# A change to a kernel

A Trainium2 kernel in raw Bass. Each change is traced through the code before it is run; then its result is given, and at the end why.

## The inputs

The reference program's inputs, by name, type and shape:

~~~text
x: float32 [8, 128, 128]
ctx_1024: float32 [8, 128, 128]
mask_Bx1xSxS2_if1: int32 [8, 1, 128, 128]
mask_BxSx1_ff1: float32 [8, 128, 1]
L0_xattn_Wv: float32 [128, 128]
L0_xattn_bv: float32 [128]
L0_xattn_Wk: float32 [128, 128]
L0_xattn_bk: float32 [128]
L0_xattn_Wq: float32 [128, 128]
L0_xattn_bq: float32 [128]
L0_xattn_Wo: float32 [128, 128]
L0_xattn_bo: float32 [128]
L0_xattn_rel_emb: float32 [128, 128]
L0_ffn_clip_x: float32 [1]
L0_ffn_clip_down: float32 [1]
L0_ffn_w_gate: float32 [352, 128]
L0_ffn_w_up: float32 [352, 128]
L0_ffn_w_down: float32 [128, 352]
L1_xattn_wq_w: float32 [128, 128]
L1_xattn_wq_b: float32 [128]
L1_xattn_wk_w: float32 [128, 128]
L1_xattn_wk_b: float32 [128]
L1_xattn_wv_w: float32 [128, 128]
L1_xattn_wv_b: float32 [128]
L1_xattn_wo_w: float32 [128, 128]
L1_xattn_wo_b: float32 [128]
L1_ffn_wqkv: float32 [2, 128, 1536]
L1_ffn_q_scale: float32 [2, 64]
L1_ffn_k_scale: float32 [2, 64]
L1_ffn_wo: float32 [2, 512, 128]
L1_ffn_ln_g: float32 [2, 128]
L1_ffn_ln_b: float32 [2, 128]
L1_ffn_w1: float32 [2, 128, 682]
L1_ffn_b1: float32 [2, 682]
L1_ffn_w2: float32 [2, 341, 128]
L1_ffn_b2: float32 [2, 128]
~~~

## The kernel

This version passes the check below. Parts that the changes do not touch are left out, as marked.

~~~python
from contextlib import ExitStack
import numpy as np
import concourse.bass as bass
from concourse import mybir
F32 = mybir.dt.float32
BF16 = mybir.dt.bfloat16
I32 = mybir.dt.int32
ALU = mybir.AluOpType
ACT = mybir.ActivationFunctionType
AX = mybir.AxisListType
P = 128
NB = 8
T = NB * P
H, D = 16, 8
G, HG = 2, 8
LH, LD = 8, 64
# ... lines 17 to 20 left out
QC = 8
# ... lines 22 to 28 left out
SOFT = 1.0 / float(np.sqrt(np.float32(D)))
C_IDENT, C_SHIFT, C_BAND, C_ROWMASK, C_ROT, C_END = 0, 128, 256, 384, 392, 392 + 256
A_WQ, A_WK, A_WV, A_WO, A_BV, A_BO, A_BQK, A_REL, A_AM, A_END = 0, 256, 512, 640, 768, 896, 1024, 1028, 1028 + 512, 1548
B_WQ, B_WK, B_WV, B_WO, B_BV, B_BO, B_BQK, B_END = 0, 128, 256, 384, 512, 640, 768, 770
Q_WG, Q_WU, Q_WD, Q_CLIP, Q_END = 0, 384, 768, 1120, 1122
# ... lines 34 to 40 left out
        at = np.clip(np.clip(np.arange(256) - 127, -64, 64) + 64, 0, 127)
# ... lines 42 to 47 left out
def constants():
# ... lines 49 to 60 left out
    scale = np.concatenate([base[None] ** power[:, None]] * 2, 1).astype(np.float32)
# ... lines 62 to 66 left out
def build(nc, x_d, ctxT_d, maskT_d, const_d, l0_d, ffn0_d, l1_d, f_d, out_d):
    with ExitStack() as stack:
# ... lines 69 to 71 left out
        def sem(name):
            if name not in sems:
                sems[name] = stack.enter_context(nc.semaphore(name))
            return sems[name]
        X = sb("X", [NB, P])
        Z = sb("Z", [NB, P])
        Y = sb("Y", [NB, P])
# ... lines 79 to 81 left out
        w_x = sb("w_x", [A_END])
        w_f0 = sb("w_f0", [Q_END])
        w_f = sb("w_f", [2, F_END])
        ident = const[:, C_IDENT:C_IDENT + P]
# ... lines 86 to 105 left out
        O = sb("O", [NB, P])
        OT = sb("OT", [NB, P])
# ... lines 108 to 117 left out
        w_x1 = w_f0[:, 0:B_END]
# ... lines 119 to 155 left out
        S1 = view(big, 0, 2, T)
        P1 = view(big, 2048, 2, T)
# ... lines 158 to 167 left out
        VL = view(blkf, 9216, 3, LH, LD + 1)
        LO = view(blkf, 10776, 2, 512)
        LOT = full[:, 0, 0:512].rearrange("p (a b) -> p a b", a=4)
        hT = full[:, 1, :].rearrange("p (n t) -> p n t", n=NB)
        ps = stack.enter_context(nc.psum_tensor("ps", [P, 8, 512], F32))
        block = stack.enter_context(nc.Block())
        @block.sync
        def _(sp):
            sp.dma_start(X[:, :, :], x_d).then_inc(sem("x_in"), 16)
            sp.dma_start(const[:, :], const_d).then_inc(sem("const_in"), 16)
            sp.dma_start(ctxT[:, :], ctxT_d).then_inc(sem("ctx_in"), 16)
            sp.dma_start(w_x[:, :], l0_d).then_inc(sem("l0_in"), 16)
            sp.dma_start(maskT, maskT_d).then_inc(sem("mask_in"), 16)
            sp.dma_start(w_f0[:, :], ffn0_d).then_inc(sem("ffn0_in"), 16)
            sp.dma_start(w_f[:, 0, :], f_d[0]).then_inc(sem("f_in"), 16)
            sp.dma_start(w_f[:, 1, :], f_d[1]).then_inc(sem("f_in"), 16)
            sp.wait_ge(sem("wq"), 7)
            sp.dma_start(w_x1, l1_d).then_inc(sem("l1_in"), 16)
            for h in range(2):
                sp.wait_ge(sem("result"), h + 1)
                sp.dma_start(out_d[:, 4 * h:4 * h + 4, :], Z[:, 4 * h:4 * h + 4, :]).then_inc(sem("stored"), 16)
            sp.wait_ge(sem("stored"), 32)
        @block.tensor
        def _(pe):
            mm, tr = nc.tensor.matmul, nc.tensor.transpose
            def add(out, l, r, start=False):
                return mm(out, l, r, start=start, stop=False, skip_group_check=True)
            def transpose_norm(k):
                for n in range(NB):
                    pe.wait_ge(sem("y"), NB * k + n + 1)
                    i = tr(ps[:, 6 + n // 4, (n % 4) * P:(n % 4 + 1) * P], Y[:, n, :], ident)
                    if n % 4 == 3:
                        i.then_inc(sem("yT_ps"), 1)
            def project(wx, w, src, g, which):
                for c in range(2):
                    i = mm(ps[:, 2 * which + c, :], wx[:, w + P * g:w + P * (g + 1)],
                           src[:, 512 * c:512 * (c + 1)], start=True, stop=True)
                i.then_inc(sem("proj_ps"), 1)
            def values(a):
                for n in range(NB):
# ... lines 208 to 227 stand in the diff
            pe.wait_ge(sem("const_in"), 16)
            transpose_norm(0)
            pe.wait_ge(sem("yT"), 2)
            project(w_x, A_WQ, YT, 0, 1)
            project(w_x, A_WK, ctxT, 1, 2)
            pe.wait_ge(sem("proj"), 2)
            project(w_x, A_WQ, YT, 1, 1)
            values(0)
            def score_chunk(c):
# ... lines 237 to 241 left out
                elif c == 2:
                    pe.wait_ge(sem("proj"), 4)
                elif c == NCH:
# ... lines 245 to 272 left out
            def weigh_values(w, n):
# ... lines 274 to 276 left out
                if n % 4 == 0 and w == 2:
                    pe.wait_ge(sem("o_norm"), n // 4 + 1)
# ... lines 279 to 282 left out
                for h in range(HG):
                    i = mm(o[:, n % 4, h, :], pt[:, h, n, q:q + 64], V[:, n, HG * g + h, :],
                           start=(n % 4 == 0 and h == 0), stop=True, skip_group_check=True)
# ... lines 286 to 289 left out
            for c in range(G * NCH + NB + 2):
                if c < G * NCH:
                    score_chunk(c)
                if 1 <= c <= G * NCH:
                    turn_chunk(c - 1)
                if 2 <= c < G * NCH + 2:
# ... lines 296 to 302 stand in the diff
            pe.wait_ge(sem("proj"), 5)
            for m in range(2):
                for t, r in enumerate(FT0):
                    pe.wait_ge(sem("wq"), 3 * m + t + 1)
                    if m == 0 and t == 0:
                        pe.wait_ge(sem("res_added"), 2)
                    i = tr(ps[:, m, 64 * t:64 * t + r // 2].bitcast(BF16),
# ... lines 310 to 312 left out
            for t, r in enumerate(FT0):
                i = tr(ps[0:r, 2, 64 * t:64 * (t + 1)].bitcast(BF16),
                       wd_i[:, P * t:P * t + r], ident_b[:, :])
            i.then_inc(sem("wqT_ps"), 1)
            mm(ps[:, 3, 0:P], wsc[:, 6:7].to_broadcast([P, P]), ident, start=True, stop=True).then_inc(sem("sdrow_ps"), 1)
            transpose_norm(1)
            def spread_max(k):
                pe.wait_ge(sem("pmax"), k + 1)
                tr(ps[0:1, 5, 0:P], pmax[:, k:k + 1], ident).then_inc(sem("pmaxT"), 1)
                pe.wait_ge(sem("gmax"), k + 1)
                mm(ps[:, 5, P:P + 1], ones[0:1, :], gmax[0:1, k:k + 1], start=True, stop=True).then_inc(sem("spread"), 1)
# ... lines 324 to 350 left out
            def scores1(n):
                if n == 0:
                    pe.wait_ge(sem("proj"), 6)
                    pe.wait_ge(sem("key_blocks"), 1)
                else:
                    pe.wait_ge(sem("less_max"), 2 * n)
                for c in range(2):
                    for g in range(G):
                        r = 64 * g
                        i = mm(ps[:, 2 * g + c, :].rearrange("p (h k) -> p h k", h=4),
                               full[r:r + 64, 2, P * n:P * (n + 1)], kblk[r:r + 64, 4 * c:4 * c + 4, n, :],
                               start=True, stop=True)
                        if c == 1:
                            i.then_inc(sem("scores1"), 1)
            def turn1(u):
                pe.wait_ge(sem("exp1"), u + 1)
                if u == 0:
                    pe.wait_ge(sem("v"), 2)
                for c in range(2):
                    if u >= 1:
                        pe.wait_ge(sem("pt1"), 2 * (u - 1) + c + 1)
                    for j in range(4):
                        i = tr(ps[:, 4 + c, P * j:P * (j + 1)], S1[:, u % 2, P * (4 * c + j):P * (4 * c + j + 1)], ident)
# ... lines 374 to 405 stand in the diff
                pe.wait_ge(sem("zT"), 2 * l + n // 4 + 1)
# ... lines 407 to 420 stand in the diff
                    pe.wait_ge(sem("kT"), b + n)
                for c in range(2):
                    for j in range(4):
                        i = tr(ps[:, 5 + c, P * j:P * (j + 1)], R[:, n % 2, P * (4 * c + j):P * (4 * c + j + 1)], ident)
                i.then_inc(sem("qkT_ps"), 1)
            def score(l, n):
# ... lines 427 to 430 left out
                for c in range(2):
                    add(ps[:, 3 + c, :], ident_b[:, :],
                        band_b[:, :].rearrange("p (o k) -> p o k", o=1).to_broadcast([P, 4, P]), start=True)
                for h in range(LH):
                    d, j = 64 * (h % 2), h // 2
                    i = add(ps[:, 3 + h % 2, P * j:P * (j + 1)], QT[d:d + 64, n % 2, j, :], KT[d:d + 64, n % 2, j, :])
                i.then_inc(sem("lscores"), 1)
            def shift(l, n):
                pe.wait_ge(sem("lmax"), NB * l + n + 1)
                for c in range(2):
                    i = add(ps[:, 3 + c, :], ident_b[:, :],
                            lneg[:, n % 2, 4 * c:4 * c + 4].rearrange("p (h o) -> p h o", o=1).to_broadcast([P, 4, P]))
                i.then_inc(sem("lshifted"), 1)
# ... lines 444 to 450 stand in the diff
                    i = tr(ps[:, 7, P * j:P * (j + 1)], LO[:, n % 2, P * j:P * (j + 1)], ident)
                i.then_inc(sem("loT_ps"), 1)
            def project_o(l, n):
                pe.wait_ge(sem("loT"), NB * l + n + 1)
                for j in range(4):
                    i = mm(ps[:, 7, 0:P], LOT[:, j, :], w_f[:, l, F_WO + P * j:F_WO + P * (j + 1)], start=(j == 0), stop=(j == 3))
                i.then_inc(sem("lwo_ps"), 1)
            def turn_p(l, n):
# ... lines 459 to 462 left out
                for c in range(2):
                    for j in range(4):
                        i = tr(ps[:, 5 + c, P * j:P * (j + 1)], S1[:, n % 2, P * (4 * c + j):P * (4 * c + j + 1)], ident)
                    i.then_inc(sem("pT_ps"), 1)
            def weigh(l, n):
                b = NB * l
                pe.wait_ge(sem("qkv_read"), b + n + 1)
                for h in range(LH):
# ... lines 471 to 473 left out
                    i = mm(ps[:, 5 + h // 4, 65 * (h % 4):65 * (h % 4 + 1)], P1[:, n % 2, P * h:P * (h + 1)],
# ... lines 475 to 481 stand in the diff
                    pe.wait_ge(sem("lexp"), NB * l + NB)
                mm(ps[:, 2 + h, 0:256].rearrange("p (n e) -> p n e", n=4), const[:, C_SHIFT:C_SHIFT + P],
                   Z[:, 4 * h:4 * h + 4, 64:128], start=True, stop=True).then_inc(sem("shift_ps"), 1)
            def turn_norm(l, h):
                for n in range(4 * h, 4 * h + 4):
                    pe.wait_ge(sem("y"), NB * (3 + l) + n + 1)
                    i = tr(ps[:, (2, 7)[h], (n % 4) * P:(n % 4 + 1) * P], Y[:, n, :], ident)
                i.then_inc(sem("yT_ps"), 1)
            unit_banks = ((0, 1), (3, 4), (0, 1), (3, 4), (5, 6), (3, 4))
            def hidden(l, u):
# ... lines 492 to 496 left out
                elif u == 1:
                    pe.wait_ge(sem("lexp"), NB * l + NB)
                elif u != 4:
                    pe.wait_ge(sem("ghid"), 6 * l + u - 1)
                elif l == 0:
                    pe.wait_ge(sem("zT"), 3)
                for m in range(2):
                    i = mm(ps[0:r, unit_banks[u][m], :], W[:, F_W1 + HID * m + P * t:F_W1 + HID * m + P * t + r],
                           YT[:, 512 * c:512 * (c + 1)], start=True, stop=True)
                i.then_inc(sem("w1_ps"), 1)
            def down(l, h):
                W = w_f[:, l, :]
                pe.wait_ge(sem("ghid"), 6 * l + 3 * h + 3)
                for n in range(4 * h, 4 * h + 4):
                    for t, r in enumerate(FT1):
                        i = mm(ps[:, (2, 7)[h], (n % 4) * P:(n % 4 + 1) * P], HG_[0:r, t, P * n:P * (n + 1)],
# ... lines 513 to 528 stand in the diff
                        qkv(l, n + 2)
                    if n + 1 < NB:
# ... lines 531 to 556 left out
                if l == 0:
                    qkv(1, 1)
                hidden(l, 5)
                down(l, 1)
                if l == 0:
                    turn_qk(1, 0)
                    turn_z(1, 1)
                    score(1, 0)
        @block.vector
        def _(dve):
# ... lines 567 to 569 left out
                i.then_inc(sem("dve_steps"), 1)
                done[0] += 1
# ... lines 572 to 577 stand in the diff
                for n in range(lo, hi):
# ... lines 579 to 584 stand in the diff
                for n in range(lo, hi):
                    v.tensor_scalar(dst[:, n, :], src[:, n, :], mv[:, n, 0:1], rstd[:, n:n + 1],
                                    ALU.subtract, ALU.mult).then_inc(sem(name), 1)
            def newton(x, r, tmp, out):
# ... lines 589 to 592 left out
                step(v.scalar_tensor_tensor(out, tmp[:, 1, :], 1.5, r, ALU.add, ALU.mult))
                settle()
            def split_stationary_step(f, A, B, C, k):
# ... lines 596 to 598 left out
                elif k == 1:
                    step(v.tensor_copy(one, left))
                elif k == 2:
# ... lines 602 to 630 left out
            def set_ring(c):
                g, q = c // NCH, (c % NCH) * QC
                for b in range(3):
                    src = (part, part1)[g][:, b, :].rearrange("p (n t o) -> p n t o", n=NB, o=1)[:, :, q:q + QC, :]
# ... lines 635 to 641 left out
            def take_values(a):
                dve.wait_ge(sem("v_ps"), a + 1)
                for c in range(2):
                    i = v.tensor_tensor(V[:, 4 * c:4 * c + 4, :, 0:D],
                                        ps[:, (6, 4)[a] + c, :].rearrange("p (n h d) -> p n h d", n=4, h=H),
                                        (w_x[:, A_BV:A_BV + P], w_x1[:, B_BV:B_BV + P])[a].rearrange("p (o h d) -> p o h d", o=1, h=H)
                                        .to_broadcast([P, 4, H, D]), ALU.add)
# ... lines 649 to 651 left out
            def divide(g, c):
# ... lines 653 to 657 left out
                step(v.tensor_tensor(r, r, w_x[:, A_AM + 4 * c:A_AM + 4 * c + 4].rearrange("p (n o) -> p n o", o=1)
                                     .to_broadcast([P, 4, HG]), ALU.mult))
                settle()
# ... lines 661 to 674 stand in the diff
                step(v.tensor_scalar(tmp, tmp, MAGIC - QMAX - 1.0, MAGIC + QMAX, ALU.max, ALU.min))
                settle()
                i = v.tensor_scalar(out, tmp, MAGIC, None, ALU.subtract)
                i.then_inc(sem(name), 1) if name else step(i)
            def quantise_weight(k):
# ... lines 680 to 682 left out
                src = w_f0[:, Q_WD:Q_WD + I0] if k == 6 else w_f0[0:r, Q_WG + P * k:Q_WG + P * (k + 1)]
# ... lines 684 to 686 left out
                step(v.tensor_reduce(sc, src, AX.X, ALU.max, apply_absolute_value=True))
# ... lines 688 to 714 left out
            for c in range(G * NCH):
# ... lines 716 to 720 left out
                v.tensor_reduce(mneg[:, c % 2, :], ps[:, 4 + c % 2, :].rearrange("p (j k) -> p j k", j=4),
                                AX.X, ALU.max).then_inc(sem("chunk_max"), 1)
                if c + RING - 1 < G * NCH:
# ... lines 724 to 737 left out
                    split_stationary_step(full[:, 1, :], stA[:, 1, :], stB[:, 1, :], T, c - 8)
                if 22 <= c < 29:
# ... lines 740 to 746 stand in the diff
            dve.wait_ge(sem("y"), 2 * NB)
            v.tensor_reduce(pmax[:, 0:1], Y[:, :, :], AX.XY, ALU.max, apply_absolute_value=True).then_inc(sem("pmax"), 1)
            settle()
            step(v.reciprocal(sig[:, :], sig[:, :]))
            def activation_scale(k):
                dve.wait_ge(sem("pmaxT"), k + 1)
                v.tensor_reduce(gmax[0:1, k:k + 1], ps[0:1, 5, 0:P], AX.X, ALU.max).then_inc(sem("gmax"), 1)
# ... lines 754 to 773 left out
            v.tensor_reduce(pmax[:, 1:2], hmax[:, :], AX.X, ALU.max).then_inc(sem("pmax"), 1)
# ... lines 775 to 786 left out
            for c in range(2):
# ... lines 788 to 790 left out
                x = X[:, 4 * c:4 * c + 4, :]
# ... lines 792 to 795 left out
                v.tensor_tensor(x, t, x, ALU.add).then_inc(sem("res_added"), 1)
            dve.wait_ge(sem("res_added"), 4)
            norm(2, X, Y, "y")
# ... lines 799 to 805 stand in the diff
                v.tensor_tensor(O[:, 2 * j:2 * j + 2, :].rearrange("p n (h d) -> p n h d", h=H), o[:, :, :, 0:D],
                                r.rearrange("p n (h o) -> p n h o", o=1).to_broadcast([P, 2, H, D]),
                                ALU.mult).then_inc(sem("o_norm"), 1)
            for u in range(G * NB):
                s = ps[:, 2 * (u % 2):2 * (u % 2) + 2, :].rearrange("p b (h k) -> p (b h) k", k=P)
                dve.wait_ge(sem("scores1"), u + 1)
                step(v.tensor_reduce(m1[:, u % 2, :], s, AX.X, ALU.max))
                settle()
                if u >= 2:
                    dve.wait_ge(sem("turned1"), 2 * (u - 1))
                v.tensor_tensor(S1[:, u % 2, :].rearrange("p (h k) -> p h k", h=HG), s,
                                m1[:, u % 2, :].rearrange("p (h o) -> p h o", o=1).to_broadcast([P, HG, P]),
# ... lines 818 to 826 stand in the diff
                dve.wait_ge(sem("squared"), b + n + 1)
                u = ps[:, 0:2, :].rearrange("p s (h j) -> p s h j", h=LH)
# ... lines 829 to 833 left out
                step(v.tensor_tensor(heads(R[:, n % 2, :]), u, tab[:, 0].to_broadcast([P, 2, LH, LD]), ALU.mult))
# ... lines 835 to 842 left out
                step(v.tensor_tensor(R[:, n % 2, :], R[:, n % 2, :], T2, ALU.add))
                step(v.tensor_reduce(ss[:, :], SQ.rearrange("p (h j) -> p h j", j=LD), AX.X, ALU.add))
# ... lines 845 to 852 left out
            def largest(l, n):
# ... lines 854 to 857 left out
                v.tensor_reduce(lneg[:, n % 2, :], ps[:, 3:5, :].rearrange("p b (h k) -> p (b h) k", k=P),
                                AX.X, ALU.max, negate=True).then_inc(sem("lmax"), 1)
            def add_output(l, n):
                dve.wait_ge(sem("lwo_ps"), NB * l + n + 1)
                v.tensor_tensor(Z[:, n, :], ps[:, 7, 0:P], Z[:, n, :], ALU.add).then_inc(sem("z"), 1)
            def divide_output(l, n):
# ... lines 864 to 870 left out
                v.tensor_tensor(LO[:, n % 2, :].rearrange("p (h b d) -> p b h d", b=2, h=4), o[:, :, :, 0:LD],
                                lrec[:, :].rearrange("p (b h o) -> p b h o", b=2, h=4).to_broadcast([P, 2, 4, LD]),
                                ALU.mult).then_inc(sem("lo_norm"), 1)
            unit_banks = ((0, 1), (3, 4), (0, 1), (3, 4), (5, 6), (3, 4))
            def gate(l, u):
                W, c, t, r = w_f[:, l, :], u // 3, u % 3, FT1[u % 3]
                dve.wait_ge(sem("gelu"), 6 * l + u + 1)
                v.scalar_tensor_tensor(HG_[0:r, t, 512 * c:512 * (c + 1)], ps[0:r, unit_banks[u][0], :],
                                       W[0:r, F_B1 + t:F_B1 + t + 1], gelu[0:r, u % 2, :],
                                       ALU.add, ALU.mult).then_inc(sem("ghid"), 1)
            def add_down(l, h):
                dve.wait_ge(sem("z_bias"), 2 * l + h + 1)
                dve.wait_ge(sem("w2_ps"), 2 * l + h + 1)
                z = Z[:, 4 * h:4 * h + 4, :]
                v.tensor_tensor(z, ps[:, (2, 7)[h], :].rearrange("p (n e) -> p n e", n=4), z, ALU.add)\
# ... lines 886 to 905 stand in the diff
                        gate(l, 0)
                    if n >= 1:
# ... lines 908 to 926 left out
        def _(act):
# ... lines 928 to 934 left out
            def root(x, tmp, out, name):
                step(a(tmp, x, ACT.Ln))
# ... lines 937 to 943 stand in the diff
                act.wait_ge(sem("proj_ps"), k + 1)
                src = ps[:, bank:bank + 2, :].rearrange("p b c -> p (b c)")
                if first is not None:
                    step(a(first, src, ACT.Identity, bias=w[:, bias:bias + 1]))
                a(full[:, slot, :], src, ACT.Identity, bias=w[:, bias:bias + 1]).then_inc(sem("proj"), 1)
            def take_norm(k, scale=1.0, bias=0.0):
                for c in range(2):
# ... lines 951 to 961 stand in the diff
            act.wait_ge(sem("l0_in"), 16)
            take_projection(0, w_x, 0, 0, A_BQK + 2, stA[:, 0, :])
            take_norm(0)
            take_projection(1, w_x, 2, 2, A_BQK)
            take_projection(2, w_x, 1, 4, A_BQK + 3, stA[:, 1, :])
            take_projection(3, w_x, 3, 2, A_BQK + 1)
            pt = PT[:, :].rearrange("p (h n q) -> p h n q", h=HG, n=NB)
            for i in range(G * NCH + 2):
                if i < G * NCH:
# ... lines 971 to 973 left out
                    a(St[:, i % 2, :], ps[:, i % 4, :], ACT.Copy).then_inc(sem("st_copied"), 1)
                if i >= 2:
                    c, q = i - 2, (i - 2) % NCH * QC
                    act.wait_ge(sem("shifted"), c + 1)
                    if c >= NCH and c % (NCH // 2) == 0:
# ... lines 979 to 985 stand in the diff
            take_projection(4, w_x1, 0, 0, B_BQK + 1)
            for m in range(2):
                act.wait_ge(sem("wqT_ps"), m + 1)
                a(wqT[:, m, :], ps[:, m, 0:I0 // 2].bitcast(BF16), ACT.Copy).then_inc(sem("wqT"), 1)
            act.wait_ge(sem("wqT_ps"), 3)
            for t, r in enumerate(FT0):
                i = a(wdT[0:r, t, :], ps[0:r, 2, 64 * t:64 * (t + 1)].bitcast(BF16), ACT.Copy)
                i.then_inc(sem("wqT"), 1) if t == 2 else step(i)
            act.wait_ge(sem("sdrow_ps"), 1)
            a(sdrow[:, :], ps[:, 3, 0:P], ACT.Copy).then_inc(sem("wqT"), 1)
# ... lines 996 to 998 left out
            for u in range(6):
# ... lines 1000 to 1003 left out
                a(silu[0:r, u % 2, :], ps[0:r, 2 * (u % 2), :], ACT.Silu, scale=gusc[0:r, t:t + 1]).then_inc(sem("silu"), 1)
            nc.scalar.preload_act_table_set(roots)
# ... lines 1006 to 1029 stand in the diff
                b = NB * l
                act.wait_ge(sem("qkv_ps"), b + n + 1)
                if b + n >= 1:
                    act.wait_ge(sem("ss"), b + n)
                a(SQ, ps[:, 0:2, :].rearrange("p b c -> p (b c)"), ACT.Square).then_inc(sem("squared"), 1)
            def take_v(l, n):
                if n >= 3:
                    act.wait_ge(sem("lo_ps"), NB * l + n - 2)
                a(VL[:, n % 3, :, 0:LD], ps[:, 2, :].rearrange("p (h d) -> p h d", h=LH), ACT.Copy)\
                    .then_inc(sem("qkv_read"), 1)
            def head_root(l, n):
                act.wait_ge(sem("ss"), NB * l + n + 1)
                root(ss[:, :], lss[:, :], lr0[:, :], "root")
            def take_turned_o(l, n):
# ... lines 1044 to 1047 left out
                a(LOT, ps[:, 7, :].rearrange("p (j t) -> p j t", j=4), ACT.Copy).then_inc(sem("loT"), 1)
            def take_turned_qk(l, n):
# ... lines 1050 to 1053 left out
                step(a(QT[:, n % 2, :, :], ps[:, 5, :].rearrange("p (j t) -> p j t", j=4), ACT.Copy))
                a(KT[:, n % 2, :, :], ps[:, 6, :].rearrange("p (j k) -> p j k", j=4), ACT.Copy).then_inc(sem("kT"), 1)
            def exponential(l, n):
# ... lines 1057 to 1060 left out
                a(S1[:, n % 2, :], ps[:, 3:5, :].rearrange("p b k -> p (b k)"), ACT.Exp).then_inc(sem("lexp"), 1)
            def take_turned_p(l, n):
                b = NB * l
                for c in range(2):
                    act.wait_ge(sem("pT_ps"), 2 * (b + n) + c + 1)
                    if n >= 2:
# ... lines 1067 to 1073 stand in the diff
                a(O[:, 4 * h:4 * h + 4, 64:128], ps[:, 2 + h, 0:256].rearrange("p (n e) -> p n e", n=4), ACT.Copy)\
                    .then_inc(sem("halves"), 1)
            def take_half_norm(l, h):
                act.wait_ge(sem("yT_ps"), 6 + 2 * l + h + 1)
                a(YT[:, 512 * h:512 * (h + 1)], ps[:, (2, 7)[h], :], ACT.Identity, bias=w_f[:, l, F_LN + 1:F_LN + 2],
                  scale=w_f[:, l, F_LN:F_LN + 1]).then_inc(sem("yT"), 1)
            unit_banks = ((0, 1), (3, 4), (0, 1), (3, 4), (5, 6), (3, 4))
            def take_gelu(l, u):
                t, r = u % 3, FT1[u % 3]
                act.wait_ge(sem("w1_ps"), 6 * l + u + 1)
                if u >= 2:
# ... lines 1085 to 1102 stand in the diff
                        nc.scalar.preload_act_table(ACT.Gelu)
                        take_gelu(l, 0)
# ... lines 1105 to 1111 stand in the diff
                        take_v(l, n + 2)
                    take_turned_p(l, n)
                    if n + 2 < NB:
                        head_root(l, n + 2)
# ... lines 1116 to 1119 left out
                nc.scalar.preload_act_table_set(roots)
                take_turned_o(l, NB - 1)
# ... lines 1122 to 1128 stand in the diff
                    take_v(1, 0)
                take_half_norm(l, 1)
                for u in range(3, 6):
                    take_gelu(l, u)
                if l == 0:
                    nc.scalar.preload_act_table_set(roots)
                    head_root(1, 0)
                    square(1, 1)
                    take_v(1, 1)
                    take_turned_qk(1, 0)
                    head_root(1, 1)
                    take_turned_z(1, 1)
        @block.gpsimd
        def _(pool):
            g_ = nc.gpsimd
            row = lambda t: t.rearrange("p (o e) -> p o e", o=1).to_broadcast([P, NB, P])
            def add_bias(k, bo, y):
                pool.wait_ge(sem("y"), y)
                g_.tensor_tensor(X[:, :, :], X[:, :, :], row(bo), ALU.add).then_inc(sem("bias_added"), 1)
            pool.wait_ge(sem("mask_in"), 16)
            g_.tensor_scalar(pen_b[:, :, :].rearrange("p n q -> p (n q)"), maskT, 0, MASKED,
                             ALU.is_equal, ALU.mult).then_inc(sem("penalties"), 1)
            pool.wait_ge(sem("l0_in"), 16)
            add_bias(0, w_x[:, A_BO:A_BO + P], NB)
            pool.wait_ge(sem("f_in"), 32)
            pool.wait_ge(sem("const_in"), 16)
            rot = const[:, C_ROT:C_ROT + 256].rearrange("p (s c j) -> p c s j", s=2, c=2)
            for l in range(2):
                sc = w_f[:, l, F_SC:F_SC + P].rearrange("p (s j) -> p s j", s=2)
                g_.tensor_tensor(tabs[:, l, 0, :, :], rot[:, 0], sc, ALU.mult).then_inc(sem("pool_steps"), 1)
                for k in (0, 32):
                    i = g_.tensor_tensor(tabs[:, l, 1, :, k:k + 32], rot[:, 1, :, k:k + 32], sc[:, :, 32 - k:64 - k], ALU.mult)
# ... lines 1161 to 1170 stand in the diff
                    z, x = Z[:, 4 * h:4 * h + 4, :], X[:, 4 * h:4 * h + 4, :]
                    pool.wait_ge(sem("halves"), 2 * l + h + 1)
                    i = g_.tensor_tensor(z, z, bias_row(w_f[:, l, F_B2:F_B2 + P]), ALU.add)
                    if l == 1:
                        i.then_inc(sem("z_bias1"), 1)
                        pool.wait_ge(sem("z_bias1"), h + 1)
                        i = g_.tensor_tensor(z, z, x, ALU.add)
# ... lines 1178 to 1211 left out
~~~

## The check

Each version is built for the chip and then run in the instruction-level simulator with its race detector on. The run must end, and the outputs must be finite and agree with the reference within bounds. A version can fail by a data race, a semaphore race, a deadlock, NaN or inf, wrong values, a read of memory that it has not written, or a refusal by the build. The simulator fills memory that was never written with NaN and refuses most reads of bytes that still belong to an earlier tile. The race detector takes semaphore waits and drains, with what follows from them, as order. Queue order serves between TensorE's matmuls and transposes, except in the row-tile case below; on another engine it does not order a compute instruction's write after an earlier compute instruction's read, whatever the distance. It also counts as data races, when nothing orders them, two engines on one PSUM bank and 32-partition quadrant, reads included; two matmuls from different row tiles of one tiling mode into one bank and quadrant; and two Pool instructions in which different Q7 cores both read or both write the same 16 partitions, the cores being counted from each operand's start partition. A wait on an engine's compute instruction covers its earlier compute instructions. Most reads of SBUF or PSUM bytes last written under another tensor's name are refused, padding included.

## Change 1, to the kernel above

~~~diff
--- before.py
+++ after.py
@@ -208,20 +208,33 @@
                     i = mm(ps[:, (6, 4)[a] + n // 4, (n % 4) * P:(n % 4 + 1) * P], ctxT[:, P * n:P * (n + 1)],
                            (w_x[:, A_WV:A_WV + P], w_x1[:, B_WV:B_WV + P])[a], start=(n % 4 == 0), stop=True, skip_group_check=True)
                 i.then_inc(sem("v_ps"), 1)
-            def output_projection(a):
+            def output_projection():
                 for n in range(NB):
                     if n % 4 == 0:
-                        pe.wait_ge(sem("o_norm"), 3 + n // 4 if a == 0 else 6 + 2 * (n // 4))
+                        pe.wait_ge(sem("o_norm"), 3 + n // 4)
                     i = tr(ps[:, n // 4, (n % 4) * P:(n % 4 + 1) * P], O[:, n, :], ident)
                     if n % 4 == 3:
                         i.then_inc(sem("oT_ps"), 1)
                 for n in range(NB):
                     if n % 4 == 0:
-                        pe.wait_ge(sem("oT"), 2 * a + n // 4 + 1)
+                        pe.wait_ge(sem("oT"), n // 4 + 1)
                     i = mm(ps[:, 2 + n // 4, (n % 4) * P:(n % 4 + 1) * P], OT[:, n, :],
-                           (w_x[:, A_WO:A_WO + P], w_x1[:, B_WO:B_WO + P])[a], start=(n % 4 == 0), stop=True, skip_group_check=True)
+                           w_x[:, A_WO:A_WO + P], start=(n % 4 == 0), stop=True, skip_group_check=True)
                     if n % 4 == 3:
                         i.then_inc(sem("wo_ps"), 1)
+            def turn_second_o(h):
+                pe.wait_ge(sem("o_norm"), 6 + 2 * h)
+                if h == 1:
+                    pe.wait_ge(sem("zT"), 1)
+                for n in range(4 * h, 4 * h + 4):
+                    i = tr(ps[:, 7, (n % 4) * P:(n % 4 + 1) * P], O[:, n, :], ident)
+                i.then_inc(sem("oT_ps"), 1)
+            def project_second_o(h):
+                pe.wait_ge(sem("oT"), 3 + h)
+                for n in range(4 * h, 4 * h + 4):
+                    i = mm(ps[:, 7, (n % 4) * P:(n % 4 + 1) * P], OT[:, n, :], w_x1[:, B_WO:B_WO + P],
+                           start=(n % 4 == 0), stop=True, skip_group_check=True)
+                i.then_inc(sem("wo_ps"), 1)
             pe.wait_ge(sem("ctx_in"), 16)
             pe.wait_ge(sem("l0_in"), 16)
             project(w_x, A_WK, ctxT, 0, 0)
@@ -296,7 +309,7 @@
                     shift_chunk(c - 2)
                 if c >= NCH // 2 + 2:
                     weigh_values((c - 2) // NB - 1, (c - 2) % NB)
-            output_projection(0)
+            output_projection()
             pe.wait_ge(sem("res_added"), 2)
             pe.wait_ge(sem("l1_in"), 16)
             project(w_x1, B_WK, ctxT, 0, 0)
@@ -374,32 +387,21 @@
                     i.then_inc(sem("turned1"), 1)
             def weigh1(u):
                 n, g = u // G, u % G
-                if u >= 8 and u % 4 == 0:
-                    pe.wait_ge(sem("o_norm"), 4 + u // 4 - 1)
+                if u in (8, 12):
+                    pe.wait_ge(sem("o_norm"), {8: 5, 12: 7}[u])
                 if u == 0:
                     pe.wait_ge(sem("v"), 2)
-                o = ps[:, 6 + n // 2 % 2, 0:288].rearrange("p (n h d) -> p n h d", n=2, h=H)
+                o = ps[:, 7 if n // 2 == 1 else 6, 0:288].rearrange("p (n h d) -> p n h d", n=2, h=H)
                 for h in range(HG):
                     if h % 4 == 0:
                         pe.wait_ge(sem("pt1"), 2 * u + h // 4 + 1)
                     i = mm(o[:, n % 2, HG * g + h, :], P1[:, u % 2, P * h:P * (h + 1)], V[:, n, HG * g + h, :],
                            start=(u % 4 == 0 and h == 0), stop=True, skip_group_check=True)
                 i.then_inc(sem("weighed1"), 1)
-            scores1(0)
-            for n in range(NB):
-                turn1(2 * n)
-                if n + 1 < NB:
-                    scores1(n + 1)
-                if n >= 1:
-                    weigh1(2 * n - 1)
-                turn1(2 * n + 1)
-                weigh1(2 * n)
-            weigh1(2 * NB - 1)
-            output_projection(1)
             def turn_z(l, h):
                 for n in range(4 * h, 4 * h + 4):
-                    pe.wait_ge(sem("z"), n + 1 if l == 0 else 2 * NB + h + 1)
-                    i = tr(ps[:, 6 + h, (n % 4) * P:(n % 4 + 1) * P], Z[:, n, :], ident)
+                    pe.wait_ge(sem("z_in") if l == 0 else sem("z"), n + 1 if l == 0 else NB + h + 1)
+                    i = tr(ps[:, 7 if l == 0 else 6 + h, (n % 4) * P:(n % 4 + 1) * P], Z[:, n, :], ident)
                 i.then_inc(sem("zT_ps"), 1)
             def qkv(l, n):
                 W, b = w_f[:, l, :], NB * l
@@ -407,14 +409,18 @@
                 if n >= 1:
                     pe.wait_ge(sem("qkv_read"), b + n)
                     pe.wait_ge(sem("rotated"), b + n)
+                elif l == 0:
+                    pe.wait_ge(sem("less_max"), G * NB)
                 for c in range(3):
                     i = mm(ps[:, c, :], hT[:, n, :], W[:, F_QKV + 512 * c:F_QKV + 512 * (c + 1)], start=True, stop=True)
                 i.then_inc(sem("qkv_ps"), 1)
             def turn_qk(l, n):
                 b = NB * l
                 pe.wait_ge(sem("rope"), b + n + 1)
-                if n == 0:
-                    pe.wait_ge(sem("zT"), 2 + l)
+                if n == 0 and l == 0:
+                    pe.wait_ge(sem("o_norm"), 8)
+                elif n == 0:
+                    pe.wait_ge(sem("zT"), 3)
                 elif n >= 2:
                     pe.wait_ge(sem("lo_norm"), b + n - 1)
                 else:
@@ -444,7 +450,7 @@
             def turn_o(l, n):
                 pe.wait_ge(sem("lo_norm"), NB * l + n + 1)
                 if n >= 1:
-                    pe.wait_ge(sem("z"), NB + 10 * l + n)
+                    pe.wait_ge(sem("z"), 10 * l + n)
                 else:
                     pe.wait_ge(sem("zT"), 2 * l + 2)
                 for j in range(4):
@@ -475,7 +481,7 @@
                            VL[:, n % 3, s, :], start=(h % 4 == 0), stop=True, skip_group_check=True)
                 i.then_inc(sem("lo_ps"), 1)
             def shift_tokens(l, h):
-                pe.wait_ge(sem("z"), NB + 10 * l + 4 * h + 4)
+                pe.wait_ge(sem("z"), 10 * l + 4 * h + 4)
                 if h == 0:
                     pe.wait_ge(sem("qkv_read"), NB * l + NB)
                 else:
@@ -513,16 +519,35 @@
                                W[0:r, F_W2 + P * t:F_W2 + P * (t + 1)], start=(n % 4 == 0 and t == 0), stop=(t == 2),
                                skip_group_check=True)
                 i.then_inc(sem("w2_ps"), 1)
-            turn_z(0, 0)
-            turn_z(0, 1)
-            pe.wait_ge(sem("f_in"), 32)
-            qkv(0, 0)
+            scores1(0)
+            for n in range(NB):
+                turn1(2 * n)
+                if n == 5:
+                    turn_second_o(0)
+                if n + 1 < NB:
+                    scores1(n + 1)
+                else:
+                    pe.wait_ge(sem("f_in"), 32)
+                    qkv(0, 0)
+                if n >= 1:
+                    weigh1(2 * n - 1)
+                turn1(2 * n + 1)
+                if n == 5:
+                    project_second_o(0)
+                if n == 6:
+                    turn_z(0, 0)
+                weigh1(2 * n)
+            weigh1(2 * NB - 1)
             qkv(0, 1)
+            turn_second_o(1)
             turn_qk(0, 0)
+            project_second_o(1)
             score(0, 0)
             for l in range(2):
                 for n in range(NB):
                     shift(l, n)
+                    if l == 0 and n == 1:
+                        turn_z(0, 1)
                     if n == 7:
                         hidden(l, 0)
                     if n + 2 < NB:
@@ -572,6 +597,9 @@
             def settle():
                 dve.wait_ge(sem("dve_steps"), done[0])
             def norm(k, src, dst, name, lo=0, hi=NB):
+                moments(k, src, lo, hi)
+                normalise(k, src, dst, name, lo, hi)
+            def moments(k, src, lo, hi):
                 for n in range(lo, hi):
                     step(v.bn_stats(stats[:, n, :], src[:, n, :]))
                 settle()
@@ -579,6 +607,7 @@
                     step(v.bn_aggr(mv[:, n, :], stats[:, n, :]))
                 settle()
                 v.tensor_scalar(ve[:, lo:hi], mv[:, lo:hi, 1], EPS, None, ALU.add).then_inc(sem("ln_var"), 1)
+            def normalise(k, src, dst, name, lo, hi):
                 dve.wait_ge(sem("ln_var"), k + 1)
                 dve.wait_ge(sem("ln_root"), k + 1)
                 newton(ve[:, lo:hi], r0[:, lo:hi], nt[:, :, lo:hi], rstd[:, lo:hi])
@@ -661,14 +690,14 @@
                 v.tensor_tensor(O[:, 4 * c:4 * c + 4, 64 * g:64 * (g + 1)].rearrange("p n (h d) -> p n h d", h=HG),
                                 o[:, :, :, 0:D], r.rearrange("p n (h o) -> p n h o", o=1).to_broadcast([P, 4, HG, D]),
                                 ALU.mult).then_inc(sem("o_norm"), 1)
-            def add_projection(a):
+            def add_projection(a, c):
                 dve.wait_ge(sem("bias_added"), a + 1)
-                for c in range(2):
-                    dve.wait_ge(sem("wo_ps"), 2 * a + c + 1)
-                    x = X[:, 4 * c:4 * c + 4, :]
-                    v.tensor_tensor(x, ps[:, 2 + c, :].rearrange("p (n e) -> p n e", n=4), x, ALU.add)\
-                        .then_inc(sem("res_added"), 1)
-                dve.wait_ge(sem("res_added"), 4 * a + 2)
+                dve.wait_ge(sem("wo_ps"), 2 * a + c + 1)
+                x = X[:, 4 * c:4 * c + 4, :]
+                v.tensor_tensor(x, ps[:, (2 + c, 7)[a], :].rearrange("p (n e) -> p n e", n=4), x, ALU.add)\
+                    .then_inc(sem("res_added"), 1)
+                if a == 1 or c == 1:
+                    dve.wait_ge(sem("res_added"), 4 * a + c + 1)
             def quantise(src, inv, tmp, out, name=None):
                 step(v.tensor_scalar(tmp, src, inv, MAGIC, ALU.mult, ALU.add))
                 settle()
@@ -740,7 +769,8 @@
                     quantise_weight(c - 22)
             for c in range(2):
                 divide(1, c)
-            add_projection(0)
+            for c in range(2):
+                add_projection(0, c)
             norm(1, X, Y, "y")
             dve.wait_ge(sem("clip_exp"), 1)
             step(v.tensor_scalar(sig[:, :], clipe[:, :], 1.0, None, ALU.add))
@@ -799,7 +829,7 @@
             take_values(1)
             def divide_pair(j):
                 dve.wait_ge(sem("weighed1"), 4 * (j + 1))
-                o = ps[:, 6 + j % 2, 0:288].rearrange("p (n h d) -> p n h d", n=2, h=H)
+                o = ps[:, 7 if j == 1 else 6, 0:288].rearrange("p (n h d) -> p n h d", n=2, h=H)
                 r = rec[:, 4 * (j % 2):4 * (j % 2) + 4, :].rearrange("p (n x) h -> p n (x h)", n=2)
                 step(v.reciprocal(r, o[:, :, :, D]))
                 settle()
@@ -818,9 +848,11 @@
                                 ALU.subtract).then_inc(sem("less_max"), 1)
                 if u >= 6 and u % 4 == 2:
                     divide_pair((u - 6) // 4)
-            divide_pair(3)
-            add_projection(1)
-            norm(3, X, Z, "z")
+                if u == 12:
+                    add_projection(1, 0)
+                    moments(3, X, 0, 4)
+                if u == 13:
+                    normalise(3, X, Z, "z_in", 0, 4)
             heads = lambda t: t.rearrange("p (s h j) -> p s h j", s=2, h=LH)
             def rotate(l, n):
                 b = NB * l
@@ -886,20 +918,26 @@
                     .then_inc(sem("z") if l == 0 else sem("result"), 1)
             def norm_half(l, h):
                 dve.wait_ge(sem("halves"), 2 * l + h + 1)
-                norm(4 + 2 * l + h, O, Y, "y", 4 * h, 4 * h + 4)
+                norm(5 + 2 * l + h, O, Y, "y", 4 * h, 4 * h + 4)
             rotate(0, 0)
             unit_norm(0, 0)
+            divide_pair(3)
             rotate(0, 1)
             unit_norm(0, 1)
             for l in range(2):
                 for n in range(NB):
                     largest(l, n)
+                    if l == 0 and n == 0:
+                        add_projection(1, 1)
+                        moments(4, X, 4, NB)
                     if n >= 1:
                         divide_output(l, n - 1)
                     if 2 <= n + 1 < NB:
                         unit_norm(l, n + 1)
                     if n + 2 < NB:
                         rotate(l, n + 2)
+                    if l == 0 and n == 0:
+                        normalise(4, X, Z, "z_in", 4, NB)
                     if n == 6:
                         norm_half(l, 0)
                     if n == 7:
@@ -937,7 +975,7 @@
                 settle()
                 a(out, tmp, ACT.Exp, scale=-0.5).then_inc(sem(name), 1)
             def norm_root(k):
-                lo, hi = (0, NB) if k < 4 else (4 * (k % 2), 4 * (k % 2) + 4)
+                lo, hi = (0, NB) if k < 3 else (4 - 4 * (k % 2), 8 - 4 * (k % 2))
                 act.wait_ge(sem("ln_var"), k + 1)
                 root(ve[:, lo:hi], lnv[:, lo:hi], r0[:, lo:hi], "ln_root")
             def take_projection(k, w, slot, bank, bias, first=None):
@@ -951,11 +989,10 @@
                     act.wait_ge(sem("yT_ps"), 2 * k + c + 1)
                     a(YT[:, 512 * c:512 * (c + 1)], ps[:, 6 + c, :], ACT.Identity, bias=bias, scale=scale)\
                         .then_inc(sem("yT"), 1)
-            def take_output(k):
-                for c in range(2):
-                    act.wait_ge(sem("oT_ps"), 2 * k + c + 1)
-                    a(OT[:, 4 * c:4 * c + 4, :], ps[:, c, :].rearrange("p (n e) -> p n e", n=4), ACT.Copy)\
-                        .then_inc(sem("oT"), 1)
+            def take_output(k, c):
+                act.wait_ge(sem("oT_ps"), 2 * k + c + 1)
+                a(OT[:, 4 * c:4 * c + 4, :], ps[:, (c, 7)[k], :].rearrange("p (n e) -> p n e", n=4), ACT.Copy)\
+                    .then_inc(sem("oT"), 1)
             roots = "natural_log_exp_and_others"
             nc.scalar.preload_act_table_set(roots)
             norm_root(0)
@@ -979,7 +1016,8 @@
                         act.wait_ge(sem("o_ps"), 2 * (c // (NCH // 2)) - 2)
                     a(pt[:, :, :, q:q + QC], ps[:, c % 4, :].rearrange("p (n q h) -> p h n q", q=QC, n=NB),
                       ACT.Exp, scale=SOFT).then_inc(sem("expd"), 1)
-            take_output(0)
+            for c in range(2):
+                take_output(0, c)
             act.wait_ge(sem("ffn0_in"), 16)
             a(clipe[:, :], w_f0[:, Q_CLIP:Q_CLIP + 2], ACT.Exp, scale=-1.0).then_inc(sem("clip_exp"), 1)
             norm_root(1)
@@ -1006,24 +1044,9 @@
             norm_root(2)
             take_norm(2)
             take_projection(5, w_x1, 2, 0, B_BQK)
-            U = G * NB
-            for u in range(U + 1):
-                if u < U:
-                    act.wait_ge(sem("less_max"), u + 1)
-                    a(S1[:, u % 2, :], S1[:, u % 2, :], ACT.Exp, scale=SOFT).then_inc(sem("exp1"), 1)
-                if u >= 1:
-                    w = u - 1
-                    for c in range(2):
-                        act.wait_ge(sem("turned1"), 2 * w + c + 1)
-                        if w >= 2:
-                            act.wait_ge(sem("weighed1"), w - 1)
-                        a(P1[:, w % 2, 512 * c:512 * (c + 1)], ps[:, 4 + c, :], ACT.Copy).then_inc(sem("pt1"), 1)
-            take_output(1)
-            norm_root(3)
-            act.wait_ge(sem("local_zeroed"), 1)
             def take_turned_z(l, h):
                 act.wait_ge(sem("zT_ps"), 2 * l + h + 1)
-                z = ps[:, 6 + h, :].rearrange("p (n t) -> p n t", n=4)
+                z = ps[:, 7 if l == 0 else 6 + h, :].rearrange("p (n t) -> p n t", n=4)
                 step(a(hT[0:64, 4 * h:4 * h + 4, :], z[0:64], ACT.Copy))
                 a(hT[64:128, 4 * h:4 * h + 4, 1:P], z[64:128, :, 0:P - 1], ACT.Copy).then_inc(sem("zT"), 1)
             def square(l, n):
@@ -1067,7 +1090,7 @@
                         act.wait_ge(sem("lo_ps"), b + n - 1)
                     a(P1[:, n % 2, 512 * c:512 * (c + 1)], ps[:, 5 + c, :], ACT.Copy).then_inc(sem("p_turned"), 1)
             def take_halves(l, h):
-                act.wait_ge(sem("z"), NB + 10 * l + 4 * h + 4)
+                act.wait_ge(sem("z"), 10 * l + 4 * h + 4)
                 step(a(O[:, 4 * h:4 * h + 4, 0:64], Z[:, 4 * h:4 * h + 4, 0:64], ACT.Copy))
                 settle()
                 act.wait_ge(sem("shift_ps"), 2 * l + h + 1)
@@ -1085,18 +1108,44 @@
                     act.wait_ge(sem("ghid"), 6 * l + u - 1)
                 a(gelu[0:r, u % 2, :], ps[0:r, unit_banks[u][1], :], ACT.Gelu,
                   bias=w_f[0:r, l, F_B1 + 3 + t:F_B1 + 4 + t]).then_inc(sem("gelu"), 1)
-            take_turned_z(0, 0)
-            take_turned_z(0, 1)
-            for n in range(2):
-                square(0, n)
-                take_v(0, n)
-                head_root(0, n)
+            U = G * NB
+            for u in range(U + 1):
+                if u < U:
+                    act.wait_ge(sem("less_max"), u + 1)
+                    a(S1[:, u % 2, :], S1[:, u % 2, :], ACT.Exp, scale=SOFT).then_inc(sem("exp1"), 1)
+                if u == 13:
+                    norm_root(3)
+                if u >= 1:
+                    w = u - 1
+                    for c in range(2):
+                        act.wait_ge(sem("turned1"), 2 * w + c + 1)
+                        if w >= 2:
+                            act.wait_ge(sem("weighed1"), w - 1)
+                        a(P1[:, w % 2, 512 * c:512 * (c + 1)], ps[:, 4 + c, :], ACT.Copy).then_inc(sem("pt1"), 1)
+                if u == 11:
+                    take_output(1, 0)
+                if u == 14:
+                    act.wait_ge(sem("h_zeroed"), 1)
+                    take_turned_z(0, 0)
+                if u == 15:
+                    act.wait_ge(sem("local_zeroed"), 1)
+                    square(0, 0)
+                    take_v(0, 0)
+            head_root(0, 0)
+            square(0, 1)
+            take_v(0, 1)
+            take_output(1, 1)
             take_turned_qk(0, 0)
+            head_root(0, 1)
             for l in range(2):
                 for n in range(NB):
                     if n == 6:
                         take_halves(l, 0)
                     exponential(l, n)
+                    if l == 0 and n == 0:
+                        norm_root(4)
+                    if l == 0 and n == 1:
+                        take_turned_z(0, 1)
                     if n + 2 < NB:
                         square(l, n + 2)
                     if n == 7:
@@ -1105,7 +1154,7 @@
                     if n + 1 < NB:
                         take_turned_qk(l, n + 1)
                     if n == 6:
-                        norm_root(4 + 2 * l)
+                        norm_root(5 + 2 * l)
                     if n >= 1:
                         take_turned_o(l, n - 1)
                     if n + 2 < NB:
@@ -1122,7 +1171,7 @@
                 take_halves(l, 1)
                 if l == 0:
                     take_turned_z(1, 0)
-                norm_root(5 + 2 * l)
+                norm_root(6 + 2 * l)
                 nc.scalar.preload_act_table(ACT.Gelu)
                 if l == 0:
                     square(1, 0)
@@ -1161,10 +1210,9 @@
                     i.then_inc(sem("tables") if l == 1 and k == 32 else sem("pool_steps"), 1)
             pool.wait_ge(sem("l1_in"), 16)
             add_bias(1, w_x1[:, B_BO:B_BO + P], 3 * NB)
+            g_.memset(hT[64:128, :, 0:1], 0.0).then_inc(sem("h_zeroed"), 1)
             pool.wait_ge(sem("scores1"), G * NB)
-            g_.memset(VL[:, :, :, LD:LD + 1], 1.0).then_inc(sem("pool_zeroed"), 1)
-            pool.wait_ge(sem("pool_zeroed"), 1)
-            g_.memset(hT[64:128, :, 0:1], 0.0).then_inc(sem("local_zeroed"), 1)
+            g_.memset(VL[:, :, :, LD:LD + 1], 1.0).then_inc(sem("local_zeroed"), 1)
             bias_row = lambda t: t.rearrange("p (o e) -> p o e", o=1).to_broadcast([P, 4, P])
             for l in range(2):
                 for h in range(2):
~~~

### Trace

1. Hunks in order.
- PE `output_projection` loses `a`; new `turn_second_o`, `project_second_o` use bank 7 (`o_norm`, `zT`, `oT`, `oT_ps`, `wo_ps`).
- `weigh1`: pairs go to banks 6, 7, 6, 6; `o_norm` waits 5 and 7. `turn_z(0,·)` uses bank 7 and the new `z_in`.
- `qkv(0,0)` waits `less_max` 16; `turn_qk(0,0)` waits `o_norm` 8; `z` counts drop by NB.
- PE main loop merges attention 1 with the start of layer 0.
- DVE: `norm` split; `add_projection(a,c)`; `divide_pair` banks; norm 3 split into 3 and 4; later indices +1.
- ACT: `norm_root` ranges; `take_output(k,c)`; `take_turned_z` bank 7; loop moved and interleaved.
- Pool: `hT` column memset moved ahead of the `scores1` wait, new `h_zeroed`.

2. `o_norm` counts. Four `divide` calls give 1..4; `divide_pair(0..3)` give 5..8, at DVE u=6, 10, 14 and after `unit_norm(0,0)`. `turn_second_o(0)` waits 6 (blocks 0-3), `(1)` waits 8. `weigh1(8)` rewrites bank 6 after 5 (pair 0 read); `weigh1(12)` after 7 (pair 2 read). The counts agree.

3. Does the n=5..7 interleave deadlock? PE n=5: `turn1(10)`, then `turn_second_o(0)` needs DVE u=10's `divide_pair(1)`, needing `weighed1` 8, issued at n=4. ACT u=11 copies w=10, then `take_output(1,0)` gives `oT` 3. `project_second_o(0)` follows `turn1(11)`, which needs `exp1` 12 from ACT u=11: given. DVE u=12 needs `scores1` 13 (issued at n=5) and `wo_ps` 3. ACT u=13 `norm_root(3)` waits `ln_var` 4 from DVE u=12; DVE u=13 `normalise` gives `z_in` 1..4; PE n=6 `turn_z(0,0)` follows `turn1(13)`. `weigh1(12)` at n=6 needs `divide_pair(2)` at DVE u=14: `scores1` 15 was issued at n=6, `turned1` 26 by `turn1(12)`, `weighed1` 12 by `weigh1(11)`. ACT u=14 needs `turned1` 28 and `zT_ps` 1, both before `weigh1(12)`. `qkv(0,0)` at n=7 needs `less_max` 16: DVE u=15 waits `turned1` 28 only. This chain runs through.

4. After the loop. `qkv(0,1)` needs `qkv_read` 1 (ACT u=15) and `rotated` 1 (`rotate(0,0)`). `turn_second_o(1)` needs `divide_pair(3)`, after `unit_norm(0,0)`, which follows `head_root(0,0)` on ACT after u=16; `weighed1` 16 is issued. `turn_qk(0,0)` needs `rope` 1. ACT: `square(0,1)`, `take_v(0,1)`, `take_output(1,1)` (`oT_ps` 4), `take_turned_qk(0,0)`, `head_root(0,1)`. `score(0,0)` then lets `largest(0,0)` run after `unit_norm(0,1)`. `moments(4)` → ACT `norm_root(4)` after `exponential(0,0)` → `normalise(4)` → `turn_z(0,1)` at PE n=1 after `shift(0,1)`. `zT` 2 is needed by `qkv(0,4)` and `turn_o(0,0)`, later. The bodies of `unit_norm` and the layer loops are partly left out; printed waits show no cycle.

5. Bank 7 in turn. Pair 1 matmuls → `divide_pair(1)` read → `o_norm` 6 → transposes → `oT_ps` 3 → ACT copy → `oT` 3 → matmuls → `wo_ps` 3 → DVE add → `z_in` → `turn_z(0,0)` → `zT_ps` 1 → ACT → `zT` 1 → `turn_second_o(1)` → `oT` 4 → `project_second_o(1)` → `wo_ps` 4 → add → `z_in` 5..8 → `turn_z(0,1)` → `zT` 2 → `turn_o(0,0)`. Every hand-over has a wait. `start=(n % 4 == 0)` clears the bank once and later columns overwrite, as the Trainium skill "PSUM — Partial Sum Buffer" allows for disjoint columns.

6. Banks 0-6. `qkv(0,0)` writes banks 0-2 after `less_max` 16, the last DVE read of scores. `turn_qk(0,0)` writes banks 5, 6 after `o_norm` 8 (bank 6) and `pt1` 32 waited in `weigh1(15)` (bank 5). `score(0,0)` on banks 3, 4 is covered likewise. Closed.

7. Norm indices. `norm_root`: k=3 → (0,4), k=4 → (4,8), k=5 → (0,4), k=6 → (4,8), 7 and 8 likewise; they match `norm(5 + 2*l + h)`. `add_projection(1,0)` waits `res_added` 5, `(1,1)` 6: two from a=0, two from the FFN, then these. `z` for l=0: `add_output` 1..8, `add_down` 9, 10; `turn_z(1,h)` waits 9+h; l=1 starts at 10. All agree.

8. The moved Pool memset. `g_.memset(hT[64:128, :, 0:1], 0.0)` writes `full[64:128, 1, 128n]`. It used to stand after `pool.wait_ge(sem("scores1"), G * NB)`; now `add_bias(1, ..., 3 * NB)`'s `y` ≥ 24 and `l1_in` precede it. Who else uses `full[:, 1]`? `take_projection(2, ..., 1, 4, ...)` writes it and `split_stationary_step(full[:, 1, :], ...)` reads it in attention 0, before DVE's `norm(2)`; `y` 24 covers those. In attention 1, `take_projection(4)` uses slot 0, `(5)` slot 2, and `scores1` reads `full[r:r+64, 2, ...]`. `YT`'s definition is left out, so whether `take_norm(2)` writes slot 1 cannot be read. The later code writes `YT` in `take_half_norm(l,0)` while `hT` is refilled by `take_turned_z(1,0)` before `hidden(l,3..5)` read `YT`; columns 0:512 versus 512:1024 would allow sharing. However `project(w_x, A_WQ, YT, 1, 1)` runs before `take_projection(2)` writes slot 1 and follows `proj` 2, which is also consistent with sharing; with sharing, though, `take_half_norm` would overwrite `hT` column 0 zeros before layer 1 with no second memset printed. That points to separate storage. The memset's reader: `h_zeroed` → ACT `take_turned_z(0,0)` → `zT` 1 → `qkv`. ACT writes columns 1:P, disjoint. Its Pool neighbours touch `X` and `VL`: both memsets start at different partitions (64 and 0) but write different tensors' bytes. The old code waited `pool_zeroed` between the `VL` memset and the `hT` memset. Does the rule on Q7 cores apply? The check counts two Pool instructions in which different cores both write the same 16 partitions, cores counted from each operand's start partition. The `hT` memset starts at partition 64, so its core 0 writes partitions 64-79; in `add_bias` (out `X`, start 0) core 4 writes partitions 64-79.

9. Is `add_bias(1)` ordered before the memset? `add_bias` ends with `.then_inc(sem("bias_added"), 1)` and no Pool wait follows; the memset is issued next. The Trainium skill "GPSIMD Engine Reference" states consecutive Pool instructions are no barrier between cores. In the old code `scores1` ≥ 16 separated them only in time, but `pool_zeroed` waited on the `VL` memset, which covers earlier Pool instructions including `add_bias(1)`. That wait is removed. Afterwards, is the `hT` memset ordered before the `VL` memset? The wait is `scores1` 16; the last `scores1(7)` is issued at PE n=6 before `turn_z(0,0)`, and ACT waits `h_zeroed` only at u=14, whose results PE sees later. No chain orders them. `add_bias(1)`/`hT` memset and `hT`/`VL` memsets are unordered pairs, each with cores 0-3 against cores 4-7 writing partitions 64-127.

10. Other SBUF overlaps: `VL`, `R`, `SQ`, `QT` against `kblk`, `S1`, `P1` depend on views left out; `local_zeroed` now precedes `square(0,0)`. `LOT` in slot 0 is written only later.

11. Weighing. Counts, banks and waits close; no cycle appears. The Pool pair of step 9 lacks any semaphore on every schedule, and the removed `pool_zeroed` wait was exactly its guard. The forecast is a data race between `add_bias(1)` and the `hT` memset.

Verdict before the run: it fails with a data race (chance of passing: 7 in 100).

### Result

The version failed with a data race.

~~~text
RaceCondition: Serialization hazard (Pool instruction with Q7 core 4 writing SBUF partitions 64-79 then Pool instruction with Q7 core 0 writing SBUF partitions 64-79): the earlier instruction is Pool instruction #14 and engine Pool is only synchronized with Pool instructions through #7 when the current instruction issues; two Q7 cores both reading, or both writing, the same 16 SBUF partitions at the same time can corrupt data and hang the Pool engine (seen on trn2 hardware). Make the Pool engine wait for the earlier instruction's completion before it issues the current one.
Earlier instruction:
I-6265 :  PL TensorTensor wait:S[y]>=24 out=[dt.float32@X_set:[[1024, 128], [1, 1024]]] in=[dt.float32@X_set:[[1024, 128], [1, 1024]], dt.float32@w_f0_set+640:[[1122, 128], [0, 8], [1, 128]]] op=AluOpType.add  update:S[bias_added]++1
Current instruction:
I-6266 :  PL Memset out=[dt.float32@full_set+263168:[[4096, 64], [128, 8]]] mode=Const constant=0  update:S[h_zeroed]++1
~~~

## Trying a fix

Step 9 found this fault: `X` starts at partition 0, so core 4 writes 64-79, while core 0 of the `hT` memset does. Pool must wait for `bias_added` 2. The unguarded `hT`/`VL` memset pair, also named there, needs `h_zeroed` 1 before the second memset.

~~~diff
--- before.py
+++ after.py
@@ -1211,5 +1211,7 @@
             pool.wait_ge(sem("l1_in"), 16)
             add_bias(1, w_x1[:, B_BO:B_BO + P], 3 * NB)
+            pool.wait_ge(sem("bias_added"), 2)
             g_.memset(hT[64:128, :, 0:1], 0.0).then_inc(sem("h_zeroed"), 1)
+            pool.wait_ge(sem("h_zeroed"), 1)
             pool.wait_ge(sem("scores1"), G * NB)
             g_.memset(VL[:, :, :, LD:LD + 1], 1.0).then_inc(sem("local_zeroed"), 1)
~~~

The two `add_bias` calls raise `bias_added` to exactly 2, and the one `hT` memset raises `h_zeroed` to 1, so both waits are met by earlier Pool instructions and add no cycle. Both core mismatches close; later printed Pool operands start at partition 0. The remaining risk is a second fault in left-out views, such as `R` or `SQ` lying over attention buffers that are still read, now that layer 0 starts earlier. Chance of passing: 72 in 100.

The patched version passed the check.

The pass confirms that the two waits, taken together, remove the reported fault and that no second fault appears in the simulator. By the code, the wait on `bias_added` orders the reported pair and the wait on `h_zeroed` orders the two memsets; the patched version was not run on a chip. The patch cures the fault and keeps the early `hT` memset, giving up only the overlap of `add_bias(1, ...)` with that memset and of the two memsets. The wait on `h_zeroed` was not tested alone. It could equally stand after the `scores1` wait.

## Why change 1 failed

The deciding rule comes from the check: in two unordered Pool instructions, different Q7 cores may not both write, or both read, the same 16 partitions, even in different tensors. In the kernel before the change, `pool.wait_ge(sem("pool_zeroed"), 1)` protected the memset, since its wait on the `VL` memset also covered earlier Pool instructions. The message says that the overlap can corrupt data and hang the Pool engine, as seen on trn2 hardware.

The trace in hindsight. The forecast was right, and steps 8 and 9 decided it. Step 8 is false in "runs before `take_projection(2)` writes slot 1": `take_projection(2)` waits for `proj_ps` 3, and `project(w_x, A_WQ, YT, 1, 1)` is the fourth projection, so nothing printed orders its read of `YT` before that write, and sharing would have been a race instead of being consistent with the code. The step's conclusion that `YT` is stored separately was an inference, as its definition is left out. Step 3 is false in "DVE u=15 waits `turned1` 28 only": that pass of the loop also waits for `scores1` 16, which PE issues at n=6 before `qkv(0,0)`, so the conclusion of the step stands. Steps 4 and 10 also rested on left-out bodies and views. The patched version differs from the failing one only in two Pool waits, and its run met neither a deadlock nor a fault from `YT` or another view. The pass does not show where `YT` is stored. The second pair of step 9 was not reported; the patch guards it.

To carry over. When a Pool compute instruction is moved, or a Pool self-wait is removed, count the Q7 cores from each operand's start partition. Where different cores of two Pool instructions both write, or both read, the same 16 partitions, even in other tensors, check that a wait, direct or through a chain, or an explicit drain orders the later instruction after the completion of the earlier one. The two need not be neighbours, and a wait on a Pool compute instruction between them also covers the earlier one if that is a compute instruction.
